# A change to a kernel

A Trainium2 kernel in raw Bass. Each change is traced through the code before it is run; then its result is given, and at the end why.

## The inputs

From the reference program:

~~~python
kernel_name = 'mk_gnn_preln_d4_gnn_r8_570dd1'
~~~

The reference program's inputs, by name, type and shape:

~~~text
x: float32 [6250, 64]
src: int32 [206250]
dst: int32 [206250]
edge_attr_32: float32 [206250, 32]
edge_attr_64: float32 [206250, 64]
L0_gnn_beta: float32 [1]
L1_gnn_eps: float32 [1]
L1_gnn_W1: float32 [64, 128]
L1_gnn_b1: float32 [128]
L1_gnn_gamma1: float32 [128]
L1_gnn_beta1: float32 [128]
L1_gnn_W2: float32 [128, 64]
L1_gnn_b2: float32 [64]
L1_gnn_gamma2: float32 [64]
L1_gnn_beta2: float32 [64]
L2_gnn_W_e: float32 [160, 64]
L2_gnn_b_e: float32 [64]
L2_gnn_W_v: float32 [128, 64]
L2_gnn_b_v: float32 [64]
~~~

## The kernel

This version passes the check below. Parts that the changes do not touch are left out, as marked.

~~~python
import numpy as np
import concourse.bass as bass
from concourse import mybir
from contextlib import ExitStack
F32 = mybir.dt.float32
I32 = mybir.dt.int32
I16 = mybir.dt.int16
F16 = mybir.dt.float16
ALU = mybir.AluOpType
ACT = mybir.ActivationFunctionType
AX = mybir.AxisListType
N, E, D = 6250, 206250, 64
D_EDGE = 32
P = 128
NT = -(-N // P)
NPAD = P * NT
NROWS = NPAD + P
G = 14
C = -(-E // (P * G))
NS = 4
GROUPS = C // NS
T = C * G
EC = G * P
W = 64
NO_NODE = 16384
MAX_PASSES = N // W + 1
BIG = 1.0e30
LN_EPS = BN_EPS = 1e-5
ROW0 = D + 2
ST0 = 2 * D + 3
S_DEN, S_MAX, S_EA, S_DEG = D, D + 1, D + 2, 2 * D + 2
NQ = -(-NPAD // 512)
PAIRS = T // 2
CP = G // 2
PW = 12
PH = PW // 2
CR = 4
CU = 4
CW = W + PW
NB = 224
SPLIT = 2.0 ** 11
assert C % NS == 0 and NS % 2 == 0 and N + W <= NROWS and G % 2 == 0 and NPAD % (2 * NB) == 0
assert C % CU == 0 and CU * CP % CR == 0 and CU % 2 == 0 and CR + 3 <= CP
def gnn_layers(nc, x_in, src_c, dst_c, dst_r, ea32_t, ea64_c, beta, eps, w1, b1, gamma1, beta1,
               w2, b2, gamma2, beta2, w_e, b_e, w_v, b_v, out):
    ctx = ExitStack()
    with ctx:
        def sb(name, shape, dt=F32):
            return ctx.enter_context(nc.sbuf_tensor(name, shape, dt))
        def ps(name, shape):
            return ctx.enter_context(nc.psum_tensor(name, shape, F32))
        def sem(name):
            return ctx.enter_context(nc.semaphore(name))
        def dram(name, shape, dt=F32):
            return nc.dram_tensor(name, shape, dt, kind="Internal").ap()
# ... lines 56 to 89 left out
        iota_col = sb("iota_col", [P, 2])
        base0 = sb("base0", [1, C], I32)
        base = sb("base", [1, C], I32)
        spans = sb("spans", [P, C, 2])
        stat = sb("stat", [P, 8])
        stat2 = sb("stat2", [P, 2 * CP])
        passes = sb("passes", [1, 2], I32)
        idx = sb("idx", [P, NS, G], I32)
        g = sb("g", [P, NS, G, ROW0])
        onehot = sb("onehot", [P, 2, G, W])
        weighted = sb("weighted", [P, G, W])
        product = sb("product", [P, G, W])
        edge_space = sb("edge_space", [P, 4 * EC])
        lhs = edge_space[0:W + D_EDGE, 0:2 * EC].rearrange("w (s e) -> w s e", s=2)
        off_window = edge_space[0:W, 2 * EC:4 * EC].rearrange("w (s e) -> w s e", s=2)
        drow = sb("drow", [W, 2, EC], I16)
        ea = sb("ea", [P, 2, G, D + 1])
        win = sb("win", [W + D_EDGE, 2, D])
        sc = sb("sc", [P, 2, 4, G])
        st_in = sb("st_in", [W, ST0])
        st_out = sb("st_out", [W, ST0])
        mrg = sb("mrg", [W, 2, 8])
        rel16 = weighted[:, :, :].rearrange("p g w -> p (g w)").bitcast(I16)[:, 0:EC]
        key, key_next, src_row = hT[:, 0:T], hT[:, T:2 * T], hT[:, 2 * T:3 * T]
        pair_min, pair_max = h_flat[:, 0:PAIRS + 2], h_flat[0:1, PAIRS + 2:2 * PAIRS + 2]
        offset = h_flat[0:1, 2 * PAIRS + 2:3 * PAIRS + 2].bitcast(I32)
        quotient, dst, place = (edge_space[:, i * T:(i + 1) * T] for i in range(3))
        iota_wide, offset_f = edge_space[:, 3 * T:3 * T + PW * NT], edge_space[0:1, 3 * T + 600:3 * T + 600 + PAIRS]
        one16 = tmp[:, :, :].rearrange("p t f -> p (t f)").bitcast(F16)
        iota16 = one16[:, 0:PW * NT]
        hot_dst = one16[:, 600:600 + 2 * CR * PW * NT].rearrange("p (s n) -> p s n", s=2 * CR)
        iota_tiles = edge_space[:, 0:P * G // 2].bitcast(F16).rearrange("p (n g) -> p n g", g=G)
        hot_next = edge_space[:, T:T + NT * G].bitcast(F16).rearrange("p (s n g) -> p s n g", s=2, g=G)
        hot_src = arena[:, 3840:3840 + P * G].bitcast(F16).rearrange("p (s n g) -> p s n g", s=2, g=G)
        src_row16 = hT[:, 3 * T:3 * T + PAIRS + CP].bitcast(F16)
        key_next16 = edge_space[:, 6300:6300 + PAIRS + CP].bitcast(F16)
        chunk_counts = [arena[:, i * 1920:i * 1920 + CW * NT // 2].bitcast(F16) for i in range(2)]
        parts = g[:, :, :, :].rearrange("p s g f -> p (s g f)").bitcast(F16)[:, 0:NT * 2 * D] \
            .rearrange("p (t f) -> p t f", f=2 * D)
        blocks = [space.bitcast(F16).rearrange("p (w a) -> p w a", a=NT)
                  for space in (arena[:, 0:NB * NT // 2], edge_space[:, 0:NB * NT // 2])]
        ps_x = ps("ps_x", [P, 16, W])
        ps_t = ps("ps_t", [P, 16, P])
        ps_ab = ps("ps_ab", [P, 2, 512])
        ps_a, ps_b = ps_ab[:, 0, :], ps_ab[:, 1, :]
        turned = ps_t[:, :, :].rearrange("p a b -> p (a b)")[:, 0:G * W].rearrange("p (g w) -> p g w", w=W)
        pair_banks = [ps_t[:, 0:8, :].rearrange("p (b x) c -> p b (x c)", b=2),
                      ps_t[:, 8:16, :].rearrange("p (b x) c -> p b (x c)", b=2),
                      ps_x[:, :, :].rearrange("p (b x) c -> p b (x c)", b=2), ps_ab[:, :, :]]
        banks = [ps_t[:, 4 * i:4 * i + 4, :].rearrange("p a b -> p (a b)") for i in range(4)]
        def iota_rows():
            return iota_row[:, 1, :].rearrange("p (o w) -> p o w", o=1).to_broadcast([P, G, W])
        def per_edge(a):
            return a.rearrange("p (g o) -> p g o", o=1).to_broadcast([P, G, W])
        def per_node(a):
            return a.rearrange("p (t o) -> p t o", o=1).to_broadcast([P, NT, D])
        def node_rows(table, width):
            return table[0:NPAD, 0:width].rearrange("(p t) f -> p t f", t=NT)
# ... lines 148 to 162 left out
        def bump(which, ins, by=1):
            ins.then_inc(which, by)
            counts[which.name] = counts.get(which.name, 0) + by
            return counts.get(which.name, 0)
        def at(which):
            return counts.get(which.name, 0)
        def link(eng, ins):
            eng.wait_ge(s_vec, bump(s_vec, ins))
# ... lines 171 to 173 left out
                def load(dst, src):
                    bump(s_load, sp.dma_start(dst, src), 16)
# ... lines 176 to 198 left out
            def _(pool):
                pool.memset(ident[:, :], 0.0).then_inc(s_pool, 1)
                pool.wait_ge(s_pool, 1)
                pool.affine_select(out=ident[:, :], in_=ident[:, :], compare_op=ALU.not_equal, fill=1.0,
                                   base=0, pattern=[[-1, P]], channel_multiplier=1).then_inc(s_pool, 1)
                pool.iota(iota_row[:, 0, :], pattern=[[1, W]], base=0, channel_multiplier=0,
                          allow_small_or_imprecise_dtypes=True).then_inc(s_pool, 1)
                pool.iota(iota_col[:, 0:1], pattern=[[0, 1]], base=0, channel_multiplier=1,
                          allow_small_or_imprecise_dtypes=True).then_inc(s_pool, 1)
                pool.wait_ge(s_pool, 4)
            @block.vector
            def _(dve):
                dve.memset(ea[:, :, :, D:D + 1], 1.0)
                dve.memset(wsd_sb[D:D + 1, 0:D], 0.0)
                link(dve, dve.memset(tmp[:, :, :], 0.0))
                dve.wait_ge(s_load, at(s_load))
# ... lines 215 to 264 left out
            def _(dve):
                link(dve, dve.memset(arena[:, :], 0.0))
                link(dve, dve.memset(state[:, :, S_MAX:S_MAX + 1], -BIG))
                counts["zeroed"] = at(s_vec)
            @block.sync
            def _(sp):
                sp.wait_ge(s_vec, counts["zeroed"])
                bump(s_store, sp.dma_start(node_rows(state0, ST0), state), 16)
                bump(s_store, sp.dma_start(state0[NPAD:NROWS, :], state[:, 0, :]), 16)
                bump(s_store, sp.dma_start(edge_counts[:, N * NT:NPAD * NT],
                                           tmp[:, :, :].rearrange("p t f -> p (t f)").bitcast(F16)
                                           [:, 0:(NPAD - N) * NT]), 16)
                for table in sums + win_rows:
                    bump(s_store, sp.dma_start(node_rows(table, D), tmp[:, :, :]), 16)
                    bump(s_store, sp.dma_start(table[NPAD:NROWS, :], tmp[:, 0, :]), 16)
                sp.wait_ge(s_store, at(s_store))
        def layernorm_relu():
            mean, var = col[:, 0, :], col[:, 1, :]
            with nc.Block() as block:
                @block.vector
                def _(dve):
                    link(dve, dve.tensor_reduce(mean, x[:, :, :], AX.X, ALU.add))
                    link(dve, dve.tensor_scalar(mean, mean, 1.0 / D, None, ALU.mult))
                    link(dve, dve.tensor_tensor(h[:, :, :], x[:, :, :], per_node(mean), ALU.subtract))
                    link(dve, dve.tensor_tensor(tmp[:, :, :], h[:, :, :], h[:, :, :], ALU.mult))
                    link(dve, dve.tensor_reduce(var, tmp[:, :, :], AX.X, ALU.add))
                    link(dve, dve.tensor_scalar(var, var, 1.0 / D, LN_EPS, ALU.mult, ALU.add))
                    counts["variance"] = at(s_vec)
                    dve.wait_ge(s_act, at(s_act) + 1)
                    link(dve, dve.reciprocal(var, var))
                    link(dve, dve.tensor_tensor(h[:, :, :], h[:, :, :], per_node(var), ALU.mult))
                    link(dve, dve.tensor_scalar(h[:, :, :], h[:, :, :], 0.0, None, ALU.max))
                @block.scalar
                def _(act):
                    act.wait_ge(s_vec, counts["variance"])
                    bump(s_act, act.activation(var, var, ACT.Sqrt))
        def transpose_nodes(rows, width, to):
# ... lines 302 to 304 left out
            with nc.Block() as block:
                @block.tensor
                def _(pe):
                    for n, t0 in enumerate(starts):
                        if n >= 2:
                            pe.wait_ge(s_vec, done + n - 1)
                        for t in range(t0, min(t0 + 4, NT)):
                            last = pe.transpose(banks[n % 2][0:width, (t - t0) * P:(t - t0 + 1) * P],
                                                rows[:, t, :], ident[:, :])
                        bump(s_pe, last)
                @block.vector
                def _(dve):
                    for n, t0 in enumerate(starts):
                        dve.wait_ge(s_pe, first + n + 1)
                        k = min(4, NT - t0)
                        bump(s_vec, dve.tensor_copy(
                            by_node[:, t0:t0 + k, :],
                            banks[n % 2][0:width, 0:k * P].rearrange("f (t p) -> f t p", t=k)))
                    dve.wait_ge(s_vec, at(s_vec))
        def project(weights, rows_in, to, bias, gamma, shift, width, stats):
            pe0, act0 = at(s_pe), at(s_act)
            mv, scale = bna[0:width, 0:2], bna[0:width, 2:3]
            with nc.Block() as block:
                @block.tensor
                def _(pe):
                    for q in range(NQ):
                        n = min(512, NPAD - 512 * q)
                        if q >= 2:
                            pe.wait_ge(s_act, act0 + q - 1)
                        bump(s_pe, pe.matmul(banks[q % 2][0:width, 0:n], weights,
                                             rows_in[:, 512 * q:512 * q + n], start=True, stop=True))
                @block.scalar
                def _(act):
                    for q in range(NQ):
                        n = min(512, NPAD - 512 * q)
                        act.wait_ge(s_pe, pe0 + q + 1)
                        bump(s_act, act.activation(to[:, 512 * q:512 * q + n], banks[q % 2][0:width, 0:n],
                                                   ACT.Identity, bias=bias))
                @block.vector
                def _(dve):
                    for q in range(NQ):
                        n = min(512, N - 512 * q)
                        dve.wait_ge(s_act, act0 + q + 1)
                        link(dve, dve.bn_stats(stats[0:width, q, :], to[:, 512 * q:512 * q + n]))
                    link(dve, dve.bn_aggr(mv, stats[0:width, :, :].rearrange("p q s -> p (q s)")))
                    link(dve, dve.tensor_scalar(scale, mv[:, 1:2], BN_EPS, None, ALU.add))
                    counts["variance"] = at(s_vec)
            with nc.Block() as block:
                @block.vector
                def _(dve):
                    dve.wait_ge(s_act, at(s_act) + 1)
                    link(dve, dve.reciprocal(scale, scale))
                    link(dve, dve.tensor_tensor(scale, scale, gamma, ALU.mult))
                    link(dve, dve.tensor_tensor(bna[0:width, 3:4], mv[:, 0:1], scale, ALU.mult))
                    link(dve, dve.tensor_tensor(bna[0:width, 4:5], shift, bna[0:width, 3:4], ALU.subtract))
                    counts["affine"] = at(s_vec)
                @block.scalar
                def _(act):
                    bump(s_act, act.activation(scale, scale, ACT.Sqrt))
                    act.wait_ge(s_vec, counts["affine"])
                    bump(s_act, act.activation(to, to, ACT.Relu, scale=scale, bias=bna[0:width, 4:5]))
                    act.wait_ge(s_act, at(s_act))
        def store_rows(pairs):
            with nc.Block() as block:
                @block.sync
                def _(sp):
                    for table, rows in pairs:
                        bump(s_store, sp.dma_start(table, rows), 16)
                    sp.wait_ge(s_store, at(s_store))
        def load_rows(rows, table):
            with nc.Block() as block:
                @block.sync
                def _(sp):
                    bump(s_load, sp.dma_start(rows, table), 16)
                    sp.wait_ge(s_load, at(s_load))
        e = {name: sem("e_" + name) for name in (
            "idx", "gathering", "rows0", "rows1", "rows2", "rows3", "loading", "rel0", "rel1", "attr0", "attr1",
            "win0", "win1", "hot", "columns", "dst", "product", "dot", "score", "spreading", "spread",
            "reducing", "top", "minus_top", "p", "turning", "turned", "weighted", "summed", "attr_summed",
            "state", "new_top", "pair", "scales", "scaled", "merged", "stored")}
        START = {"hot": 2, "dst": 2, "summed": 4, "attr_summed": 2, "turned": 2, "weighted": 1,
                 "merged": 1, "score": 1, "product": 1}
        def done(name, k):
            return k + 1 + START.get(name, 0)
        def start_counts(eng, *names):
            for name in names:
                eng.sem_inc(e[name], START[name])
        def start_windows():
            with nc.Block() as block:
                @block.vector
                def _(dve):
                    bump(s_vec, dve.tensor_copy(base[:, :], base0[:, :]))
                    bump(s_vec, dve.tensor_copy(iota_row[:, 1, :], iota_row[:, 0, :]))
                    link(dve, dve.tensor_copy(iota_col[:, 1:2], iota_col[:, 0:1]))
        def next_windows():
            with nc.Block() as block:
                @block.vector
                def _(dve):
                    dve.tensor_scalar(base[:, :], base[:, :], float(W), float(N), ALU.add, ALU.min)
                    dve.tensor_scalar(iota_row[:, 1, :], iota_row[:, 1, :], float(W), None, ALU.add)
                    dve.tensor_scalar(iota_col[:, 1:2], iota_col[:, 1:2], float(W), None, ALU.add)
        def over_windows(one_pass):
            start_windows()
            n = nc.values_load(passes[0:1, 1:2], min_val=1, max_val=MAX_PASSES)
            with nc.Fori(0, n):
                nc.gpsimd.dma_reset()
                nc.all_engine_barrier()
                for s in e.values():
                    nc.sync.sem_clear(s)
                nc.all_engine_barrier()
                one_pass()
                next_windows()
        def gather_chunks(pool, table, width):
            with pool.Fori(0, GROUPS) as i:
                for j in range(NS):
                    k = i * NS + j
                    pool.wait_ge(e["summed"], done("summed", k - NS))
                    pool.tensor_copy(idx[:, j, :], src_sb[:, bass.ds(k * G, G)]).then_inc(e["idx"], 1)
                    pool.wait_ge(e["idx"], k + 1)
                    pool.sem_inc(e["gathering"], 1)
                    for t in range(G):
                        pool.indirect_dma_start(
# ... lines 427 to 431 left out
        def window_of(eng, k):
            return eng.value_load(base[0:1, bass.ds(k, 1)], min_val=0, max_val=N)
        def attention_pass():
            def loads(i, j):
                return i * (NS * 8) + j // 2 * 16 + 16
            def over_chunks(eng, step):
                with eng.Fori(0, GROUPS - 1) as i:
                    for j in range(NS):
                        step(i, j, True)
                for j in range(NS):
                    step(GROUPS - 1, j, j < NS - 1)
            with nc.Block() as block:
                @block.gpsimd
                def _(pool):
                    gather_chunks(pool, h0_rows, ROW0)
                @block.sync
                def _(sp):
                    def load_destinations(k, s):
                        sp.wait_ge(e["hot"], done("hot", k - 2))
                        sp.sem_inc(e["loading"], 1)
                        sp.dma_start(drow[:, s, :], rel_rows[bass.ds(k, 1), :]
                                     .to_broadcast([W, EC])).then_inc(e[f"rel{s}"], 16)
                    def load_window(k, s):
                        window = window_of(sp, k)
                        sp.wait_ge(e["dst"], done("dst", k - 2))
                        sp.sem_inc(e["loading"], 1)
                        sp.dma_start(win[0:W, s, :], win_rows[0][bass.ds(window, W), :]
                                     ).then_inc(e[f"win{s}"], 16)
                    def load_attributes(k, s):
                        sp.wait_ge(e["attr_summed"], done("attr_summed", k - 2))
                        sp.sem_inc(e["loading"], 1)
                        sp.dma_start(ea[:, s, :, 0:D], ea64_c[bass.ds(k, 1), :, :, :]
                                     .rearrange("o p g f -> (o p) g f")).then_inc(e[f"attr{s}"], 16)
                    def step(i, j, more):
                        k, s = i * NS + j, j % 2
                        rows = state0[bass.ds(window_of(sp, k), W), :]
                        sp.dma_start(st_in[:, :], rows).then_inc(e["state"], 16)
                        if not (type(i) is int and j >= NS - 3):
                            load_destinations(k + 3, 1 - s)
                            load_window(k + 3, 1 - s)
                        if not (type(i) is int and j >= NS - 2):
                            load_attributes(k + 2, s)
                        sp.wait_ge(e["merged"], done("merged", k))
                        sp.sem_inc(e["loading"], 1)
                        sp.dma_start(rows, st_out[:, :]).then_inc(e["stored"], 16)
                        sp.wait_ge(e["stored"], k * 16 + 16)
                        sp.sem_inc(e["loading"], 1)
                    for k in range(2):
                        load_destinations(k, k)
# ... lines 481 to 484 left out
                    over_chunks(sp, step)
                @block.tensor
                def _(pe):
                    start_counts(pe, "dst", "summed", "attr_summed", "turned")
                    def spread_rows(i, j):
                        k, s = i * NS + j, j % 2
                        pe.wait_ge(e["hot"], done("hot", k))
                        pe.wait_ge(e[f"win{s}"], loads(i, j))
                        pe.wait_ge(e["product"], done("product", k - 1))
                        for t in range(G):
                            last = pe.matmul(ps_x[:, t, :], lhs[0:W, s, t * P:(t + 1) * P],
                                             win[0:W, s, :], start=True, stop=True)
                        last.then_inc(e["dst"], 1)
                    def spread_scores(i, j):
                        k, s = i * NS + j, j % 2
                        pe.wait_ge(e["weighted"], done("weighted", k - 1))
                        pe.wait_ge(e["score"], done("score", k))
                        pe.sem_inc(e["spreading"], 1)
                        for t in range(G):
                            last = pe.transpose(ps_t[0:W, t, :], sc[:, s, 0, t:t + 1].to_broadcast([P, W]),
                                                ident[:, :])
                        last.then_inc(e["spread"], 1)
                    def step(i, j, more):
                        k, s = i * NS + j, j % 2
                        pe.wait_ge(e["p"], k + 1)
                        pe.sem_inc(e["turning"], 1)
                        for t in range(G):
                            last = pe.transpose(turned[:, t, :], off_window[:, s, t * P:(t + 1) * P],
                                                ident[0:W, 0:W])
                        last.then_inc(e["turned"], 1)
                        if more:
                            spread_rows(i + (j + 1) // NS, (j + 1) % NS)
                        pe.wait_ge(e["merged"], done("merged", k - 1))
                        pe.wait_ge(e["weighted"], done("weighted", k))
                        for t in range(G):
                            last = pe.matmul(ps_a[0:W, 0:D + 1], weighted[:, t, :], g[:, j, t, 0:D + 1],
                                             start=(t == 0), stop=(t == G - 1))
                        last.then_inc(e["summed"], 1)
                        if more:
                            spread_scores(i + (j + 1) // NS, (j + 1) % NS)
                        pe.wait_ge(e["columns"], k + 1)
                        pe.wait_ge(e[f"attr{s}"], loads(i, j))
                        for t in range(G):
                            last = pe.matmul(ps_b[0:W, 0:D + 1], onehot[:, s, t, :], ea[:, s, t, :],
                                             start=(t == 0), stop=(t == G - 1))
                        last.then_inc(e["attr_summed"], 1)
                    spread_rows(0, 0)
                    spread_scores(0, 0)
                    over_chunks(pe, step)
                @block.vector
                def _(dve):
                    start_counts(dve, "hot", "merged", "score", "product")
                    def one_hots(i, j):
                        k, s = i * NS + j, j % 2
                        dve.wait_ge(e["turned"], done("turned", k - 2))
                        dve.wait_ge(e[f"rel{s}"], loads(i, j))
                        dve.tensor_scalar(lhs[0:W, s, :], drow[:, s, :], iota_col[0:W, 1:2], None,
                                          ALU.is_equal)
                        dve.tensor_scalar(off_window[:, s, :], drow[:, s, :], iota_col[0:W, 1:2], -2.0 * BIG,
                                          ALU.not_equal, ALU.mult).then_inc(e["hot"], 1)
                    def scores(i, j):
                        k, s = i * NS + j, j % 2
                        dve.wait_ge(e[f"rows{j}"], i * (16 * G) + 16 * G)
                        dve.wait_ge(e["dst"], done("dst", k))
                        dve.tensor_tensor(product[:, :, :], g[:, j, :, 0:D], ps_x[:, 0:G, :],
                                          ALU.mult).then_inc(e["product"], 1)
                        dve.wait_ge(e["product"], done("product", k))
                        dve.tensor_reduce(sc[:, s, 1, :], product[:, :, :], AX.X, ALU.add
                                          ).then_inc(e["dot"], 1)
                        dve.wait_ge(e["dot"], k + 1)
                        dve.scalar_tensor_tensor(sc[:, s, 0, :], sc[:, s, 1, :], par[:, 6:7],
                                                 g[:, j, :, D + 1], ALU.mult, ALU.mult
                                                 ).then_inc(e["score"], 1)
                    def maxima(i, j):
                        k, s = i * NS + j, j % 2
                        dve.wait_ge(e["spread"], k + 1)
                        dve.sem_inc(e["reducing"], 1)
                        dve.tensor_tensor_reduce(
                            out=off_window[:, s, :].rearrange("w (g p) -> w g p", p=P),
                            in0=ps_t[0:W, 0:G, :],
                            in1=off_window[:, s, :].rearrange("w (g p) -> w g p", p=P),
                            scale=1.0, scalar=-BIG, op0=ALU.add, op1=ALU.max,
                            accum_out=mrg[:, s, 0:1]).then_inc(e["top"], 1)
                        dve.wait_ge(e["top"], k + 1)
                        dve.tensor_scalar(mrg[:, s, 6:7], mrg[:, s, 0:1], -1.0, None, ALU.mult
                                          ).then_inc(e["minus_top"], 1)
                    def step(i, j, more):
                        k, s = i * NS + j, j % 2
                        dve.wait_ge(e["attr_summed"], done("attr_summed", k - 2))
                        dve.tensor_tensor(onehot[:, s, :, :], per_edge(dcol[:, bass.ds(k * G, G)]),
                                          iota_rows(), ALU.is_equal).then_inc(e["columns"], 1)
                        if more and not (type(i) is int and j == NS - 2):
                            one_hots(i + (j + 2) // NS, (j + 2) % NS)
                        if more:
                            scores(i + (j + 1) // NS, (j + 1) % NS)
                        dve.wait_ge(e["state"], k * 16 + 16)
                        dve.tensor_tensor(mrg[:, s, 1:2], mrg[:, s, 0:1], st_in[:, S_MAX:S_MAX + 1],
                                          ALU.max).then_inc(e["new_top"], 1)
                        dve.wait_ge(e["new_top"], k + 1)
                        dve.tensor_tensor(mrg[:, s, 2:3], st_in[:, S_MAX:S_MAX + 1], mrg[:, s, 1:2],
                                          ALU.subtract)
                        dve.tensor_tensor(mrg[:, s, 3:4], mrg[:, s, 0:1], mrg[:, s, 1:2],
                                          ALU.subtract).then_inc(e["pair"], 1)
                        dve.wait_ge(e["scales"], k + 1)
                        dve.tensor_scalar(st_out[:, 0:D + 1], st_in[:, 0:D + 1], mrg[:, s, 4:5], None,
                                          ALU.mult).then_inc(e["scaled"], 1)
                        dve.tensor_copy(st_out[:, S_MAX:S_MAX + 1], mrg[:, s, 1:2])
                        dve.wait_ge(e["summed"], done("summed", k))
                        dve.wait_ge(e["scaled"], k + 1)
                        dve.scalar_tensor_tensor(st_out[:, 0:D + 1], ps_a[0:W, 0:D + 1], mrg[:, s, 5:6],
                                                 st_out[:, 0:D + 1], ALU.mult, ALU.add)
                        if more:
                            maxima(i + (j + 1) // NS, (j + 1) % NS)
                        dve.wait_ge(e["attr_summed"], done("attr_summed", k))
                        dve.tensor_tensor(st_out[:, S_EA:ST0], st_in[:, S_EA:ST0],
                                          ps_b[0:W, 0:D + 1], ALU.add).then_inc(e["merged"], 1)
                    one_hots(0, 0)
                    one_hots(0, 1)
                    scores(0, 0)
                    maxima(0, 0)
                    over_chunks(dve, step)
                @block.scalar
                def _(act):
                    start_counts(act, "weighted")
                    with act.Fori(0, GROUPS) as i:
                        for j in range(NS):
                            k, s = i * NS + j, j % 2
                            act.wait_ge(e["minus_top"], k + 1)
                            act.activation(off_window[:, s, :], off_window[:, s, :], ACT.Exp,
                                           bias=mrg[:, s, 6:7]).then_inc(e["p"], 1)
                            act.wait_ge(e["summed"], done("summed", k - 1))
                            act.wait_ge(e["turned"], done("turned", k))
                            act.activation(weighted[:, :, :], turned, ACT.Copy).then_inc(e["weighted"], 1)
                            act.wait_ge(e["pair"], k + 1)
                            act.activation(mrg[:, s, 4:6], mrg[:, s, 2:4], ACT.Exp).then_inc(e["scales"], 1)
        def is_dense(eng):
            return eng.value_load(dense[0:1, 0:1], min_val=0, max_val=1)
        def sum_pass(table, total):
            with nc.Block() as block:
                @block.gpsimd
                def _(pool):
                    with pool.If(is_dense(pool) == 0):
                        gather_chunks(pool, table, D)
                @block.tensor
                def _(pe):
                    with pe.If(is_dense(pe) == 0):
                        start_counts(pe, "summed")
                        with pe.Fori(0, GROUPS) as i:
                            for j in range(NS):
                                k = i * NS + j
                                pe.wait_ge(e["hot"], done("hot", k))
                                pe.wait_ge(e[f"rows{j}"], i * (16 * G) + 16 * G)
                                pe.wait_ge(e["merged"], done("merged", k - 1))
                                for t in range(G):
                                    last = pe.matmul(ps_a[0:W, 0:D], onehot[:, j % 2, t, :], g[:, j, t, 0:D],
                                                     start=(t == 0), stop=(t == G - 1))
                                last.then_inc(e["summed"], 1)
                @block.vector
                def _(dve):
                    with dve.If(is_dense(dve) == 0):
                        start_counts(dve, "hot", "merged")
                        with dve.Fori(0, GROUPS) as i:
                            for j in range(NS):
                                k = i * NS + j
                                dve.wait_ge(e["summed"], done("summed", k - 1))
                                dve.tensor_tensor(onehot[:, j % 2, :, :], per_edge(dcol[:, bass.ds(k * G, G)]),
                                                  iota_rows(), ALU.is_equal).then_inc(e["hot"], 1)
                                dve.wait_ge(e["state"], k * 16 + 16)
                                dve.wait_ge(e["summed"], done("summed", k))
                                dve.tensor_tensor(st_out[:, 0:D], st_in[:, 0:D], ps_a[0:W, 0:D],
                                                  ALU.add).then_inc(e["merged"], 1)
                @block.scalar
                def _(act):
                    with act.If(is_dense(act) == 0):
                        with act.Fori(0, GROUPS) as i:
                            for j in range(NS):
                                add_window(act, total, i * NS + j)
        def add_window(act, total, k):
            rows = total[bass.ds(window_of(act, k), W), :]
            act.dma_start(st_in[:, 0:D], rows).then_inc(e["state"], 16)
            act.wait_ge(e["merged"], done("merged", k))
            act.dma_start(rows, st_out[:, 0:D]).then_inc(e["stored"], 16)
            act.wait_ge(e["stored"], k * 16 + 16)
        def message_pass():
            with nc.Block() as block:
                @block.gpsimd
                def _(pool):
                    gather_chunks(pool, h_rows[1], D)
                @block.sync
                def _(sp):
                    with sp.Fori(0, GROUPS) as i:
                        for j in range(NS):
                            k = i * NS + j
                            window = window_of(sp, k)
                            sp.wait_ge(e["hot"], done("hot", k - 2))
                            sp.sem_inc(e["loading"], 1)
                            sp.dma_start(drow[:, j % 2, :], rel_rows[bass.ds(k, 1), :]
                                         .to_broadcast([W, EC])).then_inc(e[f"rel{j % 2}"], 16)
                            sp.wait_ge(e["dst"], done("dst", k - 2))
                            sp.sem_inc(e["loading"], 1)
                            sp.dma_start(lhs[W:W + D_EDGE, j % 2, :], ea32_t[:, bass.ds(k * EC, EC)]
                                         ).then_inc(e[f"attr{j % 2}"], 16)
# ... lines 687 to 689 left out
                def _(pe):
                    start_counts(pe, "dst", "summed")
                    with pe.Fori(0, GROUPS) as i:
                        for j in range(NS):
# ... lines 694 to 704 left out
                            for t in range(G):
                                last = pe.matmul(ps_a[0:W, 0:D], onehot[:, j % 2, t, :], weighted[:, t, :],
                                                 start=(t == 0), stop=(t == G - 1))
                            last.then_inc(e["summed"], 1)
                @block.vector
                def _(dve):
                    start_counts(dve, "hot", "merged", "score")
                    with dve.Fori(0, GROUPS) as i:
                        for j in range(NS):
                            k = i * NS + j
                            dve.wait_ge(e["summed"], done("summed", k - 1))
                            dve.tensor_tensor(onehot[:, j % 2, :, :], per_edge(dcol[:, bass.ds(k * G, G)]),
                                              iota_rows(), ALU.is_equal)
# ... lines 718 to 722 left out
                            dve.tensor_tensor(weighted[:, :, :], g[:, j, :, 0:D], ps_x[:, 0:G, :],
                                              ALU.add).then_inc(e["score"], 1)
                            dve.wait_ge(e["state"], k * 16 + 16)
                            dve.wait_ge(e["summed"], done("summed", k))
                            dve.tensor_tensor(st_out[:, 0:D], st_in[:, 0:D], ps_a[0:W, 0:D],
                                              ALU.add).then_inc(e["merged"], 1)
                @block.scalar
                def _(act):
                    with act.Fori(0, GROUPS) as i:
                        for j in range(NS):
                            k = i * NS + j
                            rows = sums[1][bass.ds(window_of(act, k), W), :]
                            act.dma_start(st_in[:, 0:D], rows).then_inc(e["state"], 16)
                            act.wait_ge(e["score"], done("score", k))
                            act.activation(weighted[:, :, :], weighted[:, :, :], ACT.Relu
                                           ).then_inc(e["p"], 1)
                            act.wait_ge(e["merged"], done("merged", k))
                            act.dma_start(rows, st_out[:, 0:D]).then_inc(e["stored"], 16)
                            act.wait_ge(e["stored"], k * 16 + 16)
        with nc.Block() as block:
            @block.gpsimd
            def _(pool):
                pool.iota(iota_wide, pattern=[[1, PW * NT]], base=0, channel_multiplier=0,
                          allow_small_or_imprecise_dtypes=True).then_inc(s_pool, 1)
# ... lines 747 to 750 left out
                def test(place, left, right, most):
                    n = left.shape[-1]
                    link(dve, dve.tensor_tensor(offset_f[:, 0:n], left, right, ALU.subtract))
                    link(dve, dve.tensor_reduce(tests[:, place:place + 1], offset_f[:, 0:n], AX.X, ALU.max))
                    link(dve, dve.tensor_scalar(tests[:, place:place + 1], tests[:, place:place + 1],
                                                float(most), None, ALU.subtract))
# ... lines 757 to 799 left out
            def _(dve):
                link(dve, dve.memset(arena[:, 0:3840 + 2 * CP * P], 0.0))
                link(dve, dve.memset(edge_space[:, T:T + NT * G], 0.0))
                link(dve, dve.tensor_copy(iota_tiles, iota16[:, 0:P].rearrange("p (n o) -> p n o", o=1)
                                          .to_broadcast([P, P, G])))
                link(dve, dve.memset(src_row16[:, T:T + G], -1.0))
                link(dve, dve.memset(key_next16[:, T:T + G], -1.0))
# ... lines 807 to 809 left out
                def tile_hots(to, keys, first):
                    n = to.shape[1]
                    dve.tensor_tensor(to, iota_tiles[:, first:first + n, :],
                                      keys.rearrange("p (o g) -> p o g", o=1).to_broadcast([P, n, G]),
                                      ALU.is_equal)
                def source_hots(v, start, first):
                    tile_hots(hot_src[:, v, first:first + P // 2, :], src_row16[:, bass.ds(start, G)], first)
                def next_hots(v, start):
                    tile_hots(hot_next[:, v, :, :], key_next16[:, bass.ds(start, G)], 0)
# ... lines 819 to 873 left out
            def _(sp):
                with sp.Fori(0, C // CU) as i:
                    for u in range(CU):
                        c = i * CU + u
                        window = sp.value_load(base0[0:1, bass.ds(c, 1)], min_val=0, max_val=N)
                        sp.wait_ge(c_copied, c * CP + (CP + CR))
                        sp.wait_ge(c_stored, c * 16 + 32)
                        sp.dma_start(edge_counts[:, bass.ds(window * NT, W * NT)],
                                     chunk_counts[u % 2][:, 0:W * NT]).then_inc(c_stored, 16)
                sp.wait_ge(c_stored, C * 16 + 32)
# ... lines 884 to 894 left out
                def _(sp):
                    with sp.If(is_dense(sp) == 1):
                        with sp.Fori(0, n_blocks // 2) as i:
                            for s in range(2):
                                sp.wait_ge(d_product, i * 2 + (blocks_done + s + 1))
                                sp.sem_inc(d_fetched, 1)
                                sp.dma_start(blocks[s].rearrange("p w a -> p (w a)"),
                                             edge_counts[:, bass.ds(i * (2 * NB * NT) + s * NB * NT, NB * NT)]
                                             ).then_inc(d_loaded[s], 16)
# ... lines 904 to 919 left out
                def _(pe):
                    with pe.If(is_dense(pe) == 1):
                        pe.sem_inc(d_product, 2)
                        pe.wait_ge(d_parts, parts0 + 1)
                        with pe.Fori(0, n_blocks // 2) as i:
                            for s in range(2):
                                pe.wait_ge(d_loaded[s], i * 16 + (loads0 + 16))
                                pe.wait_ge(d_copied, i * 2 + (copied0 + s + 1))
                                for a in range(NT):
                                    last = pe.matmul(banks[s][:, 0:NB], parts[:, a, :], blocks[s][:, :, a],
                                                     start=(a == 0), stop=(a == NT - 1))
                                last.then_inc(d_product, 1)
                @block.scalar
                def _(act):
                    with act.If(is_dense(act) == 1):
                        act.sem_inc(d_copied, 2)
# ... lines 936 to 940 left out
                def _(pe):
                    with pe.If(is_dense(pe) == 1):
                        for n, t0 in enumerate(starts):
                            if n >= 2:
                                pe.wait_ge(d_added, added_done + n - 1)
                            for t in range(t0, min(t0 + 8, NT)):
                                last = pe.matmul(banks[n % 2][:, (t - t0) * D:(t - t0 + 1) * D],
                                                 by_node[:, t, :], halves[:, :], start=True, stop=True)
                            last.then_inc(d_rows, 1)
                @block.vector
                def _(dve):
                    with dve.If(is_dense(dve) == 1):
                        for n, t0 in enumerate(starts):
                            dve.wait_ge(d_rows, rows_done + n + 1)
                            k = min(8, NT - t0)
                            dve.tensor_copy(sums_rows[:, t0:t0 + k, :], banks[n % 2][:, 0:k * D]
                                            .rearrange("p (t f) -> p t f", f=D)).then_inc(d_added, 1)
                        dve.wait_ge(d_added, added_done + len(starts))
# ... lines 959 to 964 left out
                def _(sp):
                    with sp.If(is_dense(sp) == 0):
                        sp.dma_start(sums_rows, node_rows(total, D)).then_inc(d_gathered, 16)
                        sp.wait_ge(d_gathered, at(d_gathered) + 16)
# ... lines 969 to 974 left out
            def _(dve):
                link(dve, dve.tensor_tensor(tmp[:, :, :], h[:, :, :], h[:, :, :], ALU.mult))
                link(dve, dve.tensor_reduce(norm, tmp[:, :, :], AX.X, ALU.add))
                counts["squares"] = at(s_vec)
                link(dve, dve.tensor_copy(state[:, :, 0:D], h[:, :, :]))
                link(dve, dve.memset(state[:, :, D:D + 1], 1.0))
                dve.wait_ge(s_act, at(s_act) + 1)
                link(dve, dve.tensor_scalar(norm, norm, 1e-12, None, ALU.max))
                link(dve, dve.reciprocal(inv, norm))
                link(dve, dve.tensor_copy(state[:, :, D + 1:D + 2], col[:, 1, :].rearrange("p (t o) -> p t o", o=1)))
                link(dve, dve.tensor_tensor(tmp[:, :, :], h[:, :, :], per_node(inv), ALU.mult))
            @block.scalar
            def _(act):
                act.wait_ge(s_vec, counts["squares"])
                bump(s_act, act.activation(norm, norm, ACT.Sqrt))
# ... lines 990 to 995 left out
            def _(dve):
                link(dve, dve.tensor_scalar(norm, state[:, :, S_DEN], 1.2e-38, None, ALU.max))
                link(dve, dve.reciprocal(inv, norm))
                link(dve, dve.tensor_tensor(tmp[:, :, :], state[:, :, 0:D], per_node(inv), ALU.mult))
                link(dve, dve.tensor_tensor(x[:, :, :], x[:, :, :], tmp[:, :, :], ALU.add))
                link(dve, dve.tensor_scalar(degree, state[:, :, S_DEG], 1.0, None, ALU.max))
                link(dve, dve.reciprocal(degree, degree))
# ... lines 1003 to 1005 left out
            def _(dve):
                link(dve, dve.tensor_copy(tmp[:, :, :], state[:, :, S_EA:S_EA + D]))
# ... lines 1008 to 1010 left out
            def _(dve):
                link(dve, dve.tensor_tensor(tmp[:, :, :], tmp[:, :, :], neighbours, ALU.add))
                link(dve, dve.tensor_tensor(tmp[:, :, :], tmp[:, :, :], per_node(degree), ALU.mult))
                link(dve, dve.tensor_scalar(stat[:, 5:6], par[:, 7:8], 1.0, None, ALU.add))
                link(dve, dve.scalar_tensor_tensor(tmp[:, :, :], h[:, :, :], stat[:, 5:6], tmp[:, :, :],
                                                   ALU.mult, ALU.add))
# ... lines 1017 to 1024 left out
            def _(pe):
                for n, t0 in enumerate(starts):
                    if n >= 2:
                        pe.wait_ge(s_vec, vec0 + n - 1)
                    for t in range(t0, min(t0 + 8, NT)):
                        last = pe.transpose(banks[n % 2][:, (t - t0) * D:(t - t0 + 1) * D], by_node[:, t, :],
                                            ident[0:D, 0:D])
                    bump(s_pe, last)
            @block.vector
            def _(dve):
                for n, t0 in enumerate(starts):
                    dve.wait_ge(s_pe, pe0 + n + 1)
                    k = min(8, NT - t0)
                    bump(s_vec, dve.tensor_tensor(
                        x[:, t0:t0 + k, :], x[:, t0:t0 + k, :],
                        banks[n % 2][:, 0:k * D].rearrange("p (t f) -> p t f", f=D), ALU.add))
                dve.wait_ge(s_vec, at(s_vec))
# ... lines 1042 to 1049 left out
            def _(pe):
                pe.wait_ge(s_vec, vec0 + 1)
                for n, t0 in enumerate(starts):
                    if n >= 2:
                        pe.wait_ge(s_vec, vec0 + n)
                    for t in range(t0, min(t0 + 4, NT)):
                        last = pe.matmul(banks[n % 2][:, (t - t0) * P:(t - t0 + 1) * P], hT_nodes[:, t, :],
                                         wsd_sb[:, :], start=True, stop=True)
                    bump(s_pe, last)
            @block.vector
            def _(dve):
                bump(s_vec, dve.memset(hT[D:D + 1, :], 1.0))
                for n, t0 in enumerate(starts):
                    dve.wait_ge(s_pe, pe0 + n + 1)
                    k = min(4, NT - t0)
                    bump(s_vec, dve.tensor_copy(
                        pq[:, t0:t0 + k, :], banks[n % 2][:, 0:k * P].rearrange("p (t f) -> p t f", f=P)))
                dve.wait_ge(s_vec, at(s_vec))
# ... lines 1068 to 1072 left out
            def _(dve):
                link(dve, dve.tensor_tensor(cat[:, :, 0:D], tmp[:, :, :], per_node(degree), ALU.mult))
                link(dve, dve.tensor_copy(cat[:, :, D:2 * D], h[:, :, :]))
# ... lines 1076 to 1081 left out
            def _(pe):
                for n, t0 in enumerate(starts):
                    if n >= 2:
                        pe.wait_ge(s_vec, vec0 + n - 1)
                    for t in range(t0, min(t0 + 8, NT)):
                        last = pe.matmul(banks[n % 2][:, (t - t0) * D:(t - t0 + 1) * D], cat_nodes[:, t, :],
                                         wv_sb[:, :], start=True, stop=True)
                    bump(s_pe, last)
            @block.vector
            def _(dve):
                for n, t0 in enumerate(starts):
                    dve.wait_ge(s_pe, pe0 + n + 1)
                    k = min(8, NT - t0)
                    bump(s_vec, dve.tensor_tensor(
                        tmp[:, t0:t0 + k, :], banks[n % 2][:, 0:k * D].rearrange("p (t f) -> p t f", f=D),
                        bv_sb[:, :].rearrange("p (o f) -> p o f", o=1).to_broadcast([P, k, D]), ALU.add))
                dve.wait_ge(s_vec, at(s_vec))
                link(dve, dve.scalar_tensor_tensor(x[:, :, :], tmp[:, :, :], 0.0, x[:, :, :], ALU.max, ALU.add))
# ... lines 1100 to 1103 left out
            def _(dve):
                link(dve, dve.tensor_tensor(x[:, :, :], x[:, :, :], neighbours, ALU.add))
                counts["x"] = at(s_vec)
            @block.sync
            def _(sp):
                sp.wait_ge(s_vec, counts["x"])
                bump(s_store, sp.dma_start(out.rearrange("(p t) f -> p t f", t=NT), x[:, :, :]), 16)
                sp.wait_ge(s_store, at(s_store))
def kernel(**inputs):
    import concourse.bacc as bacc
    from concourse.bass_utils import run_bass_kernel_spmd
    arrays = lay_out(inputs)
    nc = bacc.Bacc("TRN2", target_bir_lowering=False, num_devices=1)
    args = [nc.dram_tensor(name, a.shape, mybir.dt.from_np(a.dtype), kind="ExternalInput").ap()
            for name, a in arrays.items()]
    out = nc.dram_tensor("out", (NPAD, D), F32, kind="ExternalOutput").ap()
    gnn_layers(nc, *args, out)
    r = run_bass_kernel_spmd(nc, [arrays], core_ids=[0])
    return r.results[0]["out"][0:N]
# ... lines 1123 to 1125 left out
    def edges(v, fill=0):
        return np.concatenate([v, np.full((pad, *v.shape[1:]), fill, v.dtype)])
# ... lines 1128 to 1142 left out
~~~

## The check

Each version is built for the chip and then run in the instruction-level simulator with its race detector on. The run must end, and the outputs must be finite and agree with the reference within bounds. A version can fail by a data race, a semaphore race, a deadlock, NaN or inf, wrong values, a read of memory that it has not written, or a refusal by the build. The simulator fills memory that was never written with NaN and refuses most reads of bytes that still belong to an earlier tile. The race detector takes semaphore waits and drains, with what follows from them, as order. Queue order serves between TensorE's matmuls and transposes, except in the row-tile case below; on another engine it does not order a compute instruction's write after an earlier compute instruction's read, whatever the distance. It also counts as data races, when nothing orders them, two engines on one PSUM bank and 32-partition quadrant, reads included; two matmuls from different row tiles of one tiling mode into one bank and quadrant; and two Pool instructions in which different Q7 cores both read or both write the same 16 partitions, the cores being counted from each operand's start partition. A wait on an engine's compute instruction covers its earlier compute instructions. Most reads of SBUF or PSUM bytes last written under another tensor's name are refused, padding included.

## Change 1, to the kernel above

~~~diff
--- before.py
+++ after.py
@@ -17,6 +17,7 @@
 NROWS = NPAD + P
 G = 14
 C = -(-E // (P * G))
+HALF = G // 2
 NS = 4
 GROUPS = C // NS
 T = C * G
@@ -108,7 +109,7 @@
         sc = sb("sc", [P, 2, 4, G])
         st_in = sb("st_in", [W, ST0])
         st_out = sb("st_out", [W, ST0])
-        mrg = sb("mrg", [W, 2, 8])
+        mrg = sb("mrg", [W, 2, 10])
         rel16 = weighted[:, :, :].rearrange("p g w -> p (g w)").bitcast(I16)[:, 0:EC]
         key, key_next, src_row = hT[:, 0:T], hT[:, T:2 * T], hT[:, 2 * T:3 * T]
         pair_min, pair_max = h_flat[:, 0:PAIRS + 2], h_flat[0:1, PAIRS + 2:2 * PAIRS + 2]
@@ -380,7 +381,7 @@
         e = {name: sem("e_" + name) for name in (
             "idx", "gathering", "rows0", "rows1", "rows2", "rows3", "loading", "rel0", "rel1", "attr0", "attr1",
             "win0", "win1", "hot", "columns", "dst", "product", "dot", "score", "spreading", "spread",
-            "reducing", "top", "minus_top", "p", "turning", "turned", "weighted", "summed", "attr_summed",
+            "reducing", "half_top", "top", "minus_top", "p", "turning", "turned", "weighted", "summed", "attr_summed",
             "state", "new_top", "pair", "scales", "scaled", "merged", "stored")}
         START = {"hot": 2, "dst": 2, "summed": 4, "attr_summed": 2, "turned": 2, "weighted": 1,
                  "merged": 1, "score": 1, "product": 1}
@@ -503,12 +504,14 @@
                         for t in range(G):
                             last = pe.transpose(ps_t[0:W, t, :], sc[:, s, 0, t:t + 1].to_broadcast([P, W]),
                                                 ident[:, :])
-                        last.then_inc(e["spread"], 1)
+                            if t % HALF == HALF - 1:
+                                last.then_inc(e["spread"], 1)
                     def step(i, j, more):
                         k, s = i * NS + j, j % 2
-                        pe.wait_ge(e["p"], k + 1)
-                        pe.sem_inc(e["turning"], 1)
                         for t in range(G):
+                            if t % HALF == 0:
+                                pe.wait_ge(e["p"], k * 2 + (t // HALF + 1))
+                                pe.sem_inc(e["turning"], 1)
                             last = pe.transpose(turned[:, t, :], off_window[:, s, t * P:(t + 1) * P],
                                                 ident[0:W, 0:W])
                         last.then_inc(e["turned"], 1)
@@ -557,14 +560,18 @@
                                                  ).then_inc(e["score"], 1)
                     def maxima(i, j):
                         k, s = i * NS + j, j % 2
-                        dve.wait_ge(e["spread"], k + 1)
-                        dve.sem_inc(e["reducing"], 1)
-                        dve.tensor_tensor_reduce(
-                            out=off_window[:, s, :].rearrange("w (g p) -> w g p", p=P),
-                            in0=ps_t[0:W, 0:G, :],
-                            in1=off_window[:, s, :].rearrange("w (g p) -> w g p", p=P),
-                            scale=1.0, scalar=-BIG, op0=ALU.add, op1=ALU.max,
-                            accum_out=mrg[:, s, 0:1]).then_inc(e["top"], 1)
+                        for n in range(2):
+                            part = off_window[:, s, n * HALF * P:(n + 1) * HALF * P] \
+                                .rearrange("w (g p) -> w g p", p=P)
+                            dve.wait_ge(e["spread"], k * 2 + (n + 1))
+                            dve.sem_inc(e["reducing"], 1)
+                            dve.tensor_tensor_reduce(
+                                out=part, in0=ps_t[0:W, n * HALF:(n + 1) * HALF, :], in1=part,
+                                scale=1.0, scalar=-BIG, op0=ALU.add, op1=ALU.max,
+                                accum_out=mrg[:, s, 8 + n:9 + n]).then_inc(e["half_top"], 1)
+                        dve.wait_ge(e["half_top"], k * 2 + 2)
+                        dve.tensor_tensor(mrg[:, s, 0:1], mrg[:, s, 8:9], mrg[:, s, 9:10], ALU.max
+                                          ).then_inc(e["top"], 1)
                         dve.wait_ge(e["top"], k + 1)
                         dve.tensor_scalar(mrg[:, s, 6:7], mrg[:, s, 0:1], -1.0, None, ALU.mult
                                           ).then_inc(e["minus_top"], 1)
@@ -610,8 +617,9 @@
                         for j in range(NS):
                             k, s = i * NS + j, j % 2
                             act.wait_ge(e["minus_top"], k + 1)
-                            act.activation(off_window[:, s, :], off_window[:, s, :], ACT.Exp,
-                                           bias=mrg[:, s, 6:7]).then_inc(e["p"], 1)
+                            for n in range(2):
+                                part = off_window[:, s, n * HALF * P:(n + 1) * HALF * P]
+                                act.activation(part, part, ACT.Exp, bias=mrg[:, s, 6:7]).then_inc(e["p"], 1)
                             act.wait_ge(e["summed"], done("summed", k - 1))
                             act.wait_ge(e["turned"], done("turned", k))
                             act.activation(weighted[:, :, :], turned, ACT.Copy).then_inc(e["weighted"], 1)
~~~

### Trace

1. The hunks, in order.
- `HALF = G // 2` is 14 // 2 = 7.
- `mrg` grows from [W, 2, 8] to [W, 2, 10], 16 bytes more per partition.
- A semaphore `half_top` is added to `e`, with no START entry.
- `spread_scores`: `spread` is now incremented at t = 6 and t = 13, so twice a chunk. It writes `ps_t[0:W, t, :]`.
- PE `step`: the wait on `p` is split, `k * 2 + 1` before t = 0 and `k * 2 + 2` before t = 7. It reads `off_window` and writes `turned`.
- `maxima`: two `tensor_tensor_reduce` instructions over slots 0..6 and 7..13 of `ps_t`, into `mrg` columns 8 and 9, then a max into column 0.
- Scalar engine: the Exp becomes two instructions over the column halves of `off_window`, each incrementing `p`.

2. `HALF` and the PE counts. `if t % HALF == HALF - 1` holds at t = 6 and t = 13. In chunk 0 `spread` goes to 1, then 2; in chunk 1 to 3, 4; in chunk k to 2k+1, 2k+2. C = ceil(206250 / 1792) = 116, so the last chunk, k = 115, gives 231 and 232. DVE waits for `k * 2 + (n + 1)`, which is 1, 2; 3, 4; ...; 231, 232. The counts match, and only PE increments this semaphore inside the pass. No hang lies here.

3. `mrg`. Columns 8 and 9 are written by the two reduces and read by `dve.tensor_tensor(mrg[:, s, 0:1], mrg[:, s, 8:9], mrg[:, s, 9:10], ALU.max)`. `dve.wait_ge(e["half_top"], k * 2 + 2)` stands between them: 2 for k = 0, 4 for k = 1, 232 for k = 115. Two increments a chunk from DVE reach those values. Reuse at chunk k+2 comes after the DVE wait on `top` for k + 1, which covers the read. The three operands start at partition 0 in SBUF and are fp32. No column is read before it is written.

4. Banks of `ps_t`. The tensor is [P, 16, P] fp32, so one slot t is 512 bytes and a 2 KiB bank holds four slots. `ps_x` takes 4 KiB (two banks), `ps_t` 8 KiB (four banks) and `ps_ab` 4 KiB (two banks), which is all 16 KiB, so `ps_t` starts on a bank boundary. The code's own `banks = [ps_t[:, 4 * i:4 * i + 4, :]...]` agrees. Slots 0-3, 4-7, 8-11 and 12-15 are its local banks 0 to 3. The split at 7 puts slots 4, 5, 6 in the first half and slot 7 in the second, all in local bank 1.

5. Question: can PE write slot 7 while DVE reads slots 4 to 6? For chunk 0, PE issues transposes t = 0..6; the one at t = 6 increments `spread` to 1. The loop goes straight on to t = 7, `pe.transpose(ps_t[0:W, t, :], ...)`, with no wait between. DVE, past its wait for `spread` >= 1 and its `sem_inc` of `reducing`, issues the reduce with `in0=ps_t[0:W, 0:7, :]`. That instruction reads slots 4, 5, 6 of local bank 1 on partitions 0..63, quadrants 0 and 1. The transpose t = 7 writes the same bank and the same two quadrants. The value 1 covers only t <= 6. The DVE wait for 2, which would cover t = 7, comes after the first reduce in DVE's stream.

6. Is there an order the other way, PE waiting for the first reduce before t = 7? The PE waits in `spread_scores` are `weighted` at `done("weighted", k - 1)` and `score` at `done("score", k)`, both before t = 0. For k = 0 the first needs 1, which is the START value, and the second needs 2, given by DVE before `maxima(0, 0)`. Nothing PE waits on depends on `half_top`, and no PE line waits on `reducing`. So nothing orders the two. The Trainium skill's PSUM page says that two engines on one bank and 32-partition quadrant at once collide even at different addresses, and that guarding must go by bank × quadrant. The columns being disjoint therefore does not help. The conflict stands for k = 0 and again for each later chunk.

7. Before the change, the one increment at t = 13 covered all 14 transposes before DVE's reduce, so no PE write was left in those banks. The same pair now lacks that cover only in the shared bank: slots 8 to 13 are in banks the first reduce does not read.

8. The turn-back transposes. `turned` covers 14 × 64 × 4 = 3584 bytes, local banks 0 and 1. PE writes it after `p` >= 2k+1. That Exp waited on `minus_top` >= k+1, which follows `top` and so both reduces. DVE has finished with chunk k in those banks. The scalar engine's Copy reads `turned` only after `done("turned", k)`, incremented by the last transpose. Splitting the `p` wait opens no bank conflict.

9. Exp halves in SBUF. While PE reads `off_window` columns 0..895, the second Exp rewrites columns 896..1791; these bytes are disjoint. PE waits for 2k+2 before t = 7, whose columns start at 7 × 128 = 896. `p` receives two increments a chunk from one engine, 232 at the end, and the PE waits end at 232. The DVE overwrite in `one_hots` waits on `turned`, which comes after both. That closes.

10. Values: max over two halves, each seeded by `scalar=-BIG`, equals the old maximum. `minus_top` and the bias column 6 are unchanged. `message_pass` also increments `p` with its single Relu; its waiting line is left out, but `over_windows` clears all of `e` at the start of every pass and that function is untouched.

11. Weighing: counts, `mrg`, the Exp split and `turned` hold. The fault is the boundary at slot 7 inside a bank: the PE transpose of slot 7 against the first `tensor_tensor_reduce`, unordered from chunk 0 of the first attention pass. It does not need special data, since the detector goes by semaphore order. No deadlock or uncovered read comes before it. The forecast is a data race in the form of a PSUM bank conflict.

Verdict before the run: it fails with a data race (chance of passing: 3 in 100).

### Result

The version failed with a data race.

~~~text
PsumBankConflict: PSUM bank conflict (core 0): DVE READ(ps_t) and the earlier PE WRITE(ps_t) both use PSUM bank 3, partitions 0-31, and nothing orders them: the earlier instruction is PE instruction #4894 and engine DVE is only synchronized with PE instructions through #4893.
Prior Instruction I-3042 :  PE Matmult out=[dt.float32@ps_t_set+896:[[2048, 64], [1, 128]]] in=[dt.float32@ident_set:[[128, 128], [1, 128]], dt.float32@sc_set+7:[[112, 128], [0, 64]]] start_tensor_calc=True stop_tensor_calc=True is_transpose=True tile_size=(128, 64) tile_position=(0, 0) 
Current Instruction I-3775 : DVE TENSOR_TENSOR_REDUCE_ADD_MAX out=[dt.float32@edge_space_set+3584:[[7168, 64], [1, 896]], dt.float32@mrg_set+8:[[20, 64], [1, 1]]] in=[dt.float32@ps_t_set:[[2048, 64], [1, 896]], dt.float32@edge_space_set+3584:[[7168, 64], [1, 896]], -1000000000000000000000000000000, 1] isa_opcode=174 verify=True op_name=TENSOR_TENSOR_REDUCE_ADD_MAX rd1_en=True subdim=0 shape=CustomDveShape.TTSS imm2=0.0 row=1 perf_max=0 stateful=False 
~~~

## Trying a fix

Step 5 found this fault. The message's PE write at `ps_t_set+896` is slot 7 (7 × 128), and its DVE read covers 896 values, slots 0 to 6. Bank 3 is that step's local bank 1, after the two of `ps_x`. The split must fall on a bank boundary, slot 8.

~~~diff
--- before.py
+++ after.py
@@ -18,5 +18,5 @@
 G = 14
 C = -(-E // (P * G))
-HALF = G // 2
+HALF = 8
 NS = 4
 GROUPS = C // NS
@@ -505,5 +505,5 @@
                             last = pe.transpose(ps_t[0:W, t, :], sc[:, s, 0, t:t + 1].to_broadcast([P, W]),
                                                 ident[:, :])
-                            if t % HALF == HALF - 1:
+                            if t in (HALF - 1, G - 1):
                                 last.then_inc(e["spread"], 1)
                     def step(i, j, more):
@@ -562,10 +562,10 @@
                         k, s = i * NS + j, j % 2
                         for n in range(2):
-                            part = off_window[:, s, n * HALF * P:(n + 1) * HALF * P] \
+                            part = off_window[:, s, n * HALF * P:min((n + 1) * HALF, G) * P] \
                                 .rearrange("w (g p) -> w g p", p=P)
                             dve.wait_ge(e["spread"], k * 2 + (n + 1))
                             dve.sem_inc(e["reducing"], 1)
                             dve.tensor_tensor_reduce(
-                                out=part, in0=ps_t[0:W, n * HALF:(n + 1) * HALF, :], in1=part,
+                                out=part, in0=ps_t[0:W, n * HALF:min((n + 1) * HALF, G), :], in1=part,
                                 scale=1.0, scalar=-BIG, op0=ALU.add, op1=ALU.max,
                                 accum_out=mrg[:, s, 8 + n:9 + n]).then_inc(e["half_top"], 1)
@@ -619,5 +619,5 @@
                             act.wait_ge(e["minus_top"], k + 1)
                             for n in range(2):
-                                part = off_window[:, s, n * HALF * P:(n + 1) * HALF * P]
+                                part = off_window[:, s, n * HALF * P:min((n + 1) * HALF, G) * P]
                                 act.activation(part, part, ACT.Exp, bias=mrg[:, s, 6:7]).then_inc(e["p"], 1)
                             act.wait_ge(e["summed"], done("summed", k - 1))
~~~

The first reduce now reads local banks 0 and 1, while transposes 8 to 13 write banks 2 and 3. The parts hold 8 and 6 slots. `spread` rises at t = 7 and t = 13, and PE waits for `p` before t = 0 and t = 8, so both still count two a chunk. `min` keeps the second part at column 1792. The remaining risk is a later fault that the first conflict hid; the counts and reuse orders recounted show none. Chance of passing: 90 in 100.

The patched version passed the check.

The run confirms that the fault is gone and that the check finds no other in the version as a whole; it was not run on a chip. The patch cures the fault and adds no wait. It gives up the equal halves: parts of 8 and 6 slots, the first reduce starting one transpose later. "The split must fall on a bank boundary, slot 8" is too narrow: slots 4 and 12 are also such boundaries, and a PE wait for the first reduce before transpose t = 7 would order the pair too, at the price of the overlap.

## Why change 1 failed

The rule that decides the case, from the message and the Trainium skill's PSUM page, goes by bank and 32-partition quadrant, so disjoint slots do not help. Before the change, one increment after t = 13 covered all transposes. A chip would be exposed too: the same page says that the hardware does not arbitrate, raises `PSUM_COLLISION`, and colliding reads mostly return wrong data. How often the two overlap in time there is not shown by these runs.

The trace in hindsight. The forecast was right. Step 5 decided it, resting on the bank layout of step 4. Step 6 is false in "Nothing PE waits on depends on `half_top`": the PE wait on `p` follows `minus_top`, `top` and `half_top`, and the wait on `weighted` follows those of chunk k - 1. The wait on `p` for chunk k comes after transpose t = 7 of chunk k, so the pair stays unordered. Step 10 touched `message_pass`, whose waiting line is left out. The failing run alone does not show that the counts, `mrg` and the Exp split hold. The patched version passed with all three in place, the counts still two a chunk and the Exp now split at column 1024, but no run tested any of them alone.

To carry over. When one wait over a PSUM tile is split so that a reader starts while TensorE still writes the rest, work out where the split falls in PSUM. Unless a wait orders the two, what is read and what is still being written must lie in different 2 KiB banks or in different 32-partition quadrants; for a split along the free dimension, as here, that means a bank boundary.
